# A change to a kernel

A Trainium2 kernel in raw Bass. Each change is traced through the code before it is run; then its result is given, and at the end why.

## The inputs

From the reference program:

~~~python
kernel_name = 'mk_recurrent_d2_jaxref_r8_0e49ab'
~~~

The reference program's inputs, by name, type and shape:

~~~text
L0_attn_x: float32 [4, 1024, 128]
L0_attn_w_attn: float32 [384, 128]
L0_attn_w_proj: float32 [128, 128]
L0_ffn_weight: float32 [128, 128]
L0_ffn_alpha: float32 [1]
L0_ffn_bias: float32 [128]
L1_attn_W_in: float32 [384, 128]
L1_attn_W_out: float32 [128, 128]
L1_ffn_router_w: float32 [8, 128]
L1_ffn_router_b: float32 [8]
L1_ffn_w1: float32 [8, 512, 128]
L1_ffn_b1: float32 [8, 512]
L1_ffn_w2: float32 [8, 128, 512]
L1_ffn_b2: float32 [8, 128]
L1_ffn_ln_w: float32 [128]
L1_ffn_ln_b: float32 [128]
~~~

## The kernel

This version passes the check below. Parts that the changes do not touch are left out, as marked.

~~~python
from contextlib import ExitStack
import concourse.bass as bass
import numpy as np
from concourse import mybir
F32 = mybir.dt.float32
F16 = mybir.dt.float16
BF16 = mybir.dt.bfloat16
ALU = mybir.AluOpType
ACT = mybir.ActivationFunctionType
AX = mybir.AxisListType
P = 128
B, T, C = 4, 1024, 128
NT = B * T // P
TAUS = T // P
H, D = 16, 8
# ... lines 16 to 19 left out
EPS0 = 1e-5
IL = 4
NEG = -1e30
# ... lines 23 to 30 left out
INV = float(D) ** -0.5
# ... lines 32 to 46 left out
class Tile:
    def __init__(self, t, m):
# ... lines 49 to 52 left out
        self.batch = m % 4
        self.tau = t + m // 4
        self.index = t * 4 + m
        self.exists = not self.static or 0 <= self.index < NT
        self.first = self.static and self.tau == 0
    def before(self, lag):
        return Tile(self.t, self.m - lag)
    def count(self, per, k):
        return self.t * (4 * per) + (self.m * per + k)
class Stage:
    def __init__(self, sem, per=1):
        self.sem, self.per = sem, per
    def wait(self, engine, tile, k=None):
        if tile.static and tile.index < 0:
            return
        k = self.per if k is None else k
        if tile.static and tile.index >= NT:
            tile, k = Tile(TAUS - 1, 3), self.per
        engine.wait_ge(self.sem, tile.count(self.per, k))
# ... lines 72 to 84 left out
def turn(engine, sem):
    engine.sem_inc(sem, 1)
def program(nc, x, proj_w, ffn_w, alpha, bias0, out_w, rope, eye, win_max, win_exp, pair_sel,
            router_w, router_b, cheb_w, cheb_out_w, tri, descend, earlier, slot_tab, experts_w, b1, b2, ln_w, ln_b, out):
    ctx = ExitStack()
    with ctx:
        def sb(name, shape, dt=F32):
            return ctx.enter_context(nc.sbuf_tensor(name, shape, dt))
        def bank(name, shape, dt=F32):
# ... lines 94 to 98 left out
        x_all = sb("x_all", [P, NT, C])
        xn1_all = sb("xn1_all", [P, NT, C])
        xn1t_all = sb("xn1t_all", [P, NT, P])
# ... lines 102 to 105 left out
        rope_sb = sb("rope_sb", [P, TAUS, 2 * D])
        eye_sb = sb("eye_sb", [P, P])
# ... lines 108 to 114 left out
        half_sb = sb("half_sb", [P, 1])
# ... lines 116 to 118 left out
        xn, xnt, xn1, xn1t = (early[:, 4 * P * i:4 * P * i + 4 * P].rearrange("p (b c) -> p b c", b=4) for i in range(4))
# ... lines 120 to 129 left out
        rot = sb("rot", [P, 2, 2, 2 * C])
        xs = sb("xs", [P, 4, 2 * H, 4, D], F16)
# ... lines 132 to 140 left out
        sg = sb("sg", [P, C])
        stats1 = sb("stats1", [P, 4, 6])
        mv1 = sb("mv1", [P, 4, 2])
        rstd1 = sb("rstd1", [P, 4, 2])
# ... lines 145 to 189 left out
        t_ps = bank("t_ps", [P, 4, P])
        y_ps = bank("y_ps", [P, 4, P])
        tb_ps = t_ps[:, :, :].rearrange("p a b -> p (a b)").bitcast(BF16)
        carry = early[0:1, 0:B * ORD * SW].rearrange("p (b w) -> p b w", b=B)
        last_sb = early[:, 0:2 * ORD * SW].rearrange("p (b w) -> p b w", b=2)
        y2, e2, res0, acc0 = (xs[:, i, :, :, :].rearrange("p h s d -> p (h s d)").bitcast(F32).rearrange("p (b c) -> p b c", b=B)
                              for i in range(4))
        cheb = early1[:, :].rearrange("p (m j w) -> p j m w", m=5, j=ORD)
        xin, xg16 = (xs[:, 2 * i:2 * i + 2, :, :, :].rearrange("p b h s d -> p (b h s d)") for i in range(2))
# ... lines 199 to 201 left out
        s1_all = xn1t_all
# ... lines 203 to 205 left out
        gel = [rot[:, i, :, :].rearrange("p a b -> p (a b)") for i in range(2)] + \
# ... lines 207 to 215 left out
        xt_ps = t_ps[:, :, :].rearrange("p a b -> p (a b)").bitcast(F16)
# ... lines 217 to 245 left out
        s_turn_pool, s_turn_dve = sem("s_turn_pool"), sem("s_turn_dve")
        xn_transposed = stage("xn_transposed")
        projected = stage("projected")
        qk_transposed = stage("qk_transposed")
# ... lines 250 to 253 left out
        y_transposed = stage("y_transposed")
        yn_transposed = stage("yn_transposed")
        out_projected = stage("out_projected")
        xn1_transposed = stage("xn1_transposed")
        routed = stage("routed")
        xnt_copied = stage("xnt_copied")
        high_ready = stage("high_ready")
# ... lines 261 to 266 left out
        xn1t_copied = stage("xn1t_copied")
# ... lines 268 to 271 left out
        rotated = stage("rotated", 6)
        gate_in_ready = stage("gate_in_ready")
        y_normed = stage("y_normed", 2)
        gate_steps = stage("gate_steps", 8)
        xn1_ready = stage("xn1_ready")
        logits_ready = stage("logits_ready")
        rstd_ready = stage("rstd_ready", 2)
        parts_doubled = stage("parts_doubled", 2)
        values_kept = stage("values_kept")
        rstd1_ready = stage("rstd1_ready", 2)
        xn1_stored = stage("xn1_stored", 4)
# ... lines 283 to 317 left out
        def _(sp):
            xv = x.rearrange("b (t p) c -> p t b c", p=P)
            xo = x_all[:, :, :].rearrange("p (t b) c -> p t b c", b=B)
            weights = [(wp[:, 0:3 * C], proj_w), (wraw[:, :], ffn_w), (alpha_sb[:, :], alpha), (bias0_sb[:, :], bias0),
                       (wo[:, :], out_w), (rope_sb[:, :, :], rope), (eye_sb[:, :], eye), (rw[:, :], router_w),
# ... lines 323 to 377 left out
                    load_up(i + 2)
                if 0 < i <= PASSES:
                    store(i - 1)
                if c < NT - B:
                    carry_row(c)
                if 0 <= i < PASSES - 2:
                    load_down(i + 2)
            for n in range(TAUS):
                sp.wait_ge(s_result, n + 1)
                sp.dma_start(out.rearrange("b (t p) c -> p t b c", p=P)[:, n, :, :], res[n % 2]).then_inc(s_out[n % 2], 16)
            sp.wait_ge(s_out[0], 16 * TAUS // 2)
            sp.wait_ge(s_out[1], 16 * TAUS // 2)
        @block.gpsimd
        def _(pool):
            pool.dma_start(eye16_sb[:, :], eye).then_inc(s_masks, 16)
            pool.dma_start(eyeb_sb[:, :], eye).then_inc(s_masks, 16)
            pool.dma_start(winm_sb[:, :, :], win_max).then_inc(s_masks, 16)
            pool.dma_start(pair_sb[:, :, :], pair_sel).then_inc(s_masks, 16)
            pool.dma_start(early_sb[:, :], earlier).then_inc(s_masks, 16)
            for b in range(4):
                pool.dma_start(mm_sb[0:W, b, :], win_exp).then_inc(s_masks, 16)
            sent = [0]
            def send(rows):
                for i in range(sent[0], sent[0] + rows):
                    n, k = i // 2, i % 2
                    for g in range(3):
                        if i == 2 * GROUPS[g][0]:
                            pool.wait_ge(s_slots, g + 1)
                    pool.wait_ge(xn1_stored.sem, 4 * (n + 1))
# ... lines 407 to 413 stand in the diff
                    nc.gpsimd.tensor_copy(xn1_all[:, l4.index, :].rearrange("p (a b) -> p a b", b=IL), xn1[:, l4.batch, :].rearrange("p (b a) -> p a b", b=IL)).then_inc(xn1_stored.sem, 1)
                    turn(pool, s_turn_pool)
                    nc.gpsimd.tensor_copy(x16[:, l4.index, 0:C].rearrange("p (a b) -> p a b", b=IL), xn1[:, l4.batch, :].rearrange("p (b a) -> p a b", b=IL)).then_inc(xn1_stored.sem, 1)
# ... lines 417 to 425 stand in the diff
                    turn(pool, s_turn_pool)
                    nc.gpsimd.tensor_copy(vd[:, n.batch, 0, :, :], vd[:, n.batch, 2, :, :]).then_inc(values_kept.sem, 1)
                    send(first)
                    high_ready.wait(pool, n)
                    qk_transposed.wait(pool, n.before(4))
                    turn(pool, s_turn_pool)
                    nc.gpsimd.tensor_copy(xs[:, n.batch, 0:H, 2, :], xs[:, n.batch, 0:H, 0, :]).then_inc(parts_doubled.sem, 1)
                    turn(pool, s_turn_pool)
                    nc.gpsimd.tensor_copy(xs[:, n.batch, H:2 * H, 1, :], xs[:, n.batch, H:2 * H, 0, :]).then_inc(parts_doubled.sem, 1)
                if head.exists:
                    stats_ready.wait(pool, head)
                    turn(pool, s_turn_pool)
# ... lines 438 to 443 stand in the diff
                    blocks = bass.ds(l3.index * 2, 2)
                    weights_split.wait(pool, l3.before(1))
                    turn(pool, s_turn_pool)
                    nc.gpsimd.tensor_copy(split_sb[:, :, 0, :], experts_sb[:, blocks, :]).then_inc(weights_split.sem, 1)
                    weights_split.wait(pool, l3, 1)
                    turn(pool, s_turn_pool)
                    nc.gpsimd.tensor_tensor(split_sb[:, :, 1, :], experts_sb[:, blocks, :], split_sb[:, :, 0, :], ALU.subtract).then_inc(weights_split.sem, 1)
                    weights_split.wait(pool, l3, 2)
# ... lines 452 to 462 stand in the diff
                    after(pool, s_pass_done, i - 1)
                    nc.gpsimd.tensor_tensor(hid[i % 2][:, 1, f, :], gel[f], hid[i % 2][:, 0, f, :], ALU.subtract).then_inc(s_low, 1)
            def gather(n):
                for b in range(B):
                    for k in range(2):
                        nc.gpsimd.indirect_dma_start(yg[:, 2 * (B * n + b) + k, :], None, ybuf,
                                                     bass.IndirectOffsetOnAxis(ap=slots[:, k, B * n + b:B * n + b + 1], axis=0)).then_inc(s_gathered[n], 16)
            def deviation(n):
                pool.wait_ge(s_spread, B * (n + 1))
                nc.gpsimd.tensor_tensor(rstd2[:, n % 2, 0, :], mv2[:, n % 2, :, 1], eps2_sb[:, :], ALU.add).then_inc(s_rstd2, 1)
                pool.wait_ge(s_rstd2, 2 * n + 1)
                nc.gpsimd.tensor_tensor(rstd2[:, n % 2, 1, :], rstd2[:, n % 2, 0, :], half_sb[:, 0:1].to_broadcast([P, B]), ALU.pow).then_inc(s_rstd2, 1)
            for n in range(8):
                step(Tile(0, n))
            with pool.Fori(2, 6) as t:
                for k in range(4):
                    step(Tile(t, k))
            pool.wait_ge(s_zeroed, 16 * BLOCKS)
            for n in range(8):
                step(Tile(6, n), 2, 1)
            step(Tile(TAUS, 0), 2, 1)
            step(Tile(TAUS, 1), 0, 1)
            step(Tile(TAUS, 2))
            step(Tile(TAUS, 3))
            send(10)
            step(Tile(TAUS, 4))
            send(6)
            step(Tile(TAUS, 5))
            send(2 * NT - sent[0])
            for i in range(PASSES):
                low_parts(i)
            pool.wait_ge(s_rows_out[0], 16 * ((PASSES + 1) // 2))
            pool.wait_ge(s_rows_out[1], 16 * (PASSES // 2))
            for n in range(5):
                gather(n)
            for n in range(TAUS):
                deviation(n)
                if n + 5 < TAUS:
                    gather(n + 5)
        @block.scalar
        def _(act):
            def step(head):
                n, l2, l3, l4 = (head.before(i) for i in (1, 3, 4, 6))
                def exponentials(j):
                    scored.wait(act, l2, j + 1)
                    weighted.wait(act, l2.before(1), j + 1)
                    nc.scalar.activation(pexp[:, j, :, :], e_ps[j % 2][:, :, :], ACT.Exp,
                                         scale=float(D) ** -0.5).then_inc(exp_ready.sem, 1)
                if l3.exists:
                    gate_in_ready.wait(act, l3)
                    gate_steps.wait(act, l3.before(1), 1)
                    nc.scalar.activation(ez[:, :], z[:, l3.batch, :], ACT.Tanh, scale=0.5).then_inc(gate_exp_ready.sem, 1)
# ... lines 515 to 531 stand in the diff
                        for a in range(2):
# ... lines 533 to 543 stand in the diff
                    yn_transposed.wait(act, l3)
                    out_projected.wait(act, l3.before(1))
                    nc.scalar.copy(ynt[:, :], t_ps[:, 3, :]).then_inc(ynt_copied.sem, 1)
                if l2.exists:
                    exponentials(3)
                if n.exists:
                    scored.wait(act, n.before(4))
                    qk_copied.wait(act, n.before(4))
                    nc.scalar.copy(kt[:, n.batch, :, 0:W], kt[:, n.batch, :, P:W + P]).then_inc(qk_copied.sem, 1) if not n.first else \
                        nc.scalar.copy(kt[:, n.batch, :, 0:W], kt[:, n.batch, :, 0:W]).then_inc(qk_copied.sem, 1)
                    qk_transposed.wait(act, n)
                    nc.scalar.copy(qt[:, n.batch, :, :], q_ps[:, 0:NG, :]).then_inc(qk_copied.sem, 1)
                    qk_copied.wait(act, n, 1)
                    nc.scalar.copy(kt[:, n.batch, :, W:W + P], q_ps[:, NG:2 * NG, :]).then_inc(qk_copied.sem, 1)
                if l2.exists:
                    weighted.wait(act, l2)
                    y_transposed.wait(act, l2.before(1))
                    nc.scalar.copy(yts[:, :], y_ps[:, 0:2, :].rearrange("p a b -> p (a b)")).then_inc(yt_copied.sem, 1)
            act.wait_ge(s_cleared, 1)
            nc.scalar.activation(ez[:, 0:1], ones_sb[:, 0:1], ACT.Exp)
            act.wait_ge(s_values_cleared, 2)
            pipeline(act, step, 6)
            act.wait_ge(s_late_weights, 16 * 9)
            nc.scalar.mul(w_in[:, 0:2 * C], w_in[:, 0:2 * C], INV * R1).then_inc(s_scaled, 1)
            act.wait_ge(s_chosen, 3)
            nc.scalar.activation(rs[:, 5, :], rs[:, 4, :], ACT.Exp).then_inc(s_route_exp, 1)
            act.wait_ge(s_late_weights, 16 * 9)
            weighted.wait(act, Tile(TAUS, 0))
            values_kept.wait(act, Tile(TAUS, 0))
            def v_copy(c):
                act.wait_ge(s_projected2, c + 1)
                after(act, s_keys, keys_steps(c - 1) if c > 1 else 0)
                nc.scalar.copy(vs[:, c % 2, :], p_ps[:, 2 * C:3 * C]).then_inc(s_v_copied, 1)
# ... lines 577 to 585 left out
            def last_copy(c):
# ... lines 587 to 589 left out
                act.wait_ge(xn1_stored.sem, 4 * NT)
                if c >= 2:
                    act.wait_ge(s_carry[(c - 2) % B], 16 * ((c - 2) // B + 1))
                nc.scalar.copy(last_sb[96:P, c % 2, 0:3 * SW], cc_ps[0][96:P, 0:3 * SW])
                nc.scalar.copy(last_sb[96:P, c % 2, 3 * SW:5 * SW], cc_ps[1][96:P, 0:2 * SW]).then_inc(s_carry_copied, 1)
            def oc_copy(c):
                act.wait_ge(s_oc_transposed, c + 1)
                after(act, s_projected_out, c)
                nc.scalar.copy(oct_[:, :], o_ps).then_inc(s_oc_copied, 1)
# ... lines 599 to 612 left out
            def rows_copy(i):
# ... lines 614 to 617 left out
                nc.scalar.copy(xg16[:, i % 2, :, :].rearrange("p s t -> p (s t)"), xt_ps).then_inc(s_rows_copied, 1)
            def y_copy(i):
# ... lines 620 to 623 left out
                nc.scalar.copy(ysb[:, i % 2, :, :], d_ps[i % 2]).then_inc(s_y_copied, 1)
# ... lines 625 to 650 left out
            def cw_copy(n):
                act.wait_ge(s_cw_transposed, n + 1)
                after(act, s_bias_summed, n - 1)
                nc.scalar.copy(cwt[:, n % 2, :, :], m_ps[n % 2][0:E, :, :]).then_inc(s_cw_copied, 1)
# ... lines 655 to 662 left out
        def _(pe):
            pe.wait_ge(s_ternary_steps, 1)
            pe.wait_ge(s_cleared, 1)
            nc.tensor.matmul(t_ps[:, 0, 0:1], ones_sb[:, :], wsum[:, 0:1], start=True, stop=True).then_inc(s_abs_summed, 1)
# ... lines 667 to 682 left out
            def window(n, j):
                c = j // 2
                ps = m_ps[j % 2]
                maxima_ready.wait(pe, n.before(1), 3 + j) if j < 2 else maxima_ready.wait(pe, n, j - 1)
# ... lines 687 to 702 left out
            def offsets(n, j):
# ... lines 704 to 706 left out
                exp_ready.wait(pe, n.before(1), 3 + j) if j < 2 else exp_ready.wait(pe, n, j - 1)
# ... lines 708 to 726 left out
            def weigh(n, j):
# ... lines 728 to 730 left out
                after(pe, s_counts_read, counted[0])
                yt_copied.wait(pe, n.before(1))
                for part in range(3):
                    for i in range(2):
                        g = 2 * gg + i
                        o = y_ps[VW * g:VW * g + VW, jp, :]
                        v = vd[:, n.batch, :, jp * NG + g, :]
                        w = pexp[:, j, i, :]
                        if part == 0:
                            nc.tensor.matmul(o, v[:, 1, :], w[:, 0:P], start=True, stop=True, skip_group_check=True)
                        elif part == 1:
                            if not n.first:
                                nc.tensor.matmul(o[:, 0:W], v[:, 0, :], w[:, P:P + W], start=False, stop=True, skip_group_check=True)
                        else:
                            last = nc.tensor.matmul(o[:, W:P], v[:, 2, :], w[:, P + W:2 * P], start=False, stop=True, skip_group_check=True)
                last.then_inc(weighted.sem, 1)
            def step(head):
                n, l1, l2, l3, l4 = (head.before(i) for i in (1, 2, 3, 4, 6))
                if l1.exists:
                    window(l1, 0)
                    window(l1, 1)
                if l2.exists:
                    offsets(l2, 0)
                if l1.exists:
                    max_scores(l1, 0)
                    max_scores(l1, 1)
                if l2.exists:
                    scores(l2, 0)
                logits_ready.wait(pe, l4.before(1))
# ... lines 760 to 768 stand in the diff
                if l2.exists:
                    offsets(l2, 1)
                    scores(l2, 1)
                    weigh(l2, 0)
                if n.exists:
                    xnt_copied.wait(pe, n)
# ... lines 775 to 781 stand in the diff
                    nc.tensor.transpose(t_ps[:, 3, :], yts[:, P:2 * P], eye_sb[:, :]).then_inc(y_transposed.sem, 1)
                if l1.exists:
                    window(l1, 2)
                    window(l1, 3)
                if l2.exists:
                    offsets(l2, 2)
                if l1.exists:
                    max_scores(l1, 2)
                    max_scores(l1, 3)
                if l2.exists:
# ... lines 792 to 797 stand in the diff
                if n.exists:
                    rotated.wait(pe, n)
                    parts_doubled.wait(pe, n)
                    high_ready.wait(pe, n)
                    qk_copied.wait(pe, l1)
                    if n.static and n.index == 0:
                        pe.wait_ge(s_masks, 16 * 9)
                    for i in range(2 * NG):
                        last = nc.tensor.transpose(q_ps[:, i, :], xs[:, n.batch, 4 * i:4 * i + 4, :, :].rearrange("p h s d -> p (h s d)"),
                                                   eye16_sb[:, :])
                    last.then_inc(qk_transposed.sem, 1)
                if l4.exists:
                    xnt_copied.wait(pe, n)
                    xn1t_copied.wait(pe, l4)
                    ynt_copied.wait(pe, l3)
                    nc.tensor.matmul(t_ps[:, 1, 0:8], xn1t[:, l4.batch, :], rw[:, :], start=True, stop=True).then_inc(routed.sem, 1)
                if l3.exists:
                    ynt_copied.wait(pe, l3)
                    rotated.wait(pe, n, 3)
                    values_placed.wait(pe, n)
                    gate_in_ready.wait(pe, n)
                    nc.tensor.matmul(p_ps[:, 0:C], ynt[:, :], wo[:, :], start=True, stop=True).then_inc(out_projected.sem, 1)
                if l2.exists:
                    scores(l2, 3)
                if l1.exists:
                    maxima_ready.wait(pe, l1)
                    ynt_copied.wait(pe, l3)
                    for c in range(2):
                        last = nc.tensor.transpose(tb_ps[0:NPAIR, c * P:c * P + P], mneg[:, l1.batch, c, :], eyeb_sb[:, :])
# ... lines 827 to 846 left out
            def project(c):
# ... lines 848 to 850 left out
                pe.wait_ge(xn1_stored.sem, 4 * (c + 1))
                nc.tensor.matmul(p_ps[:, 0:3 * C], xn1t_all[:, c, :], w_in[:, :], start=True, stop=True).then_inc(s_projected2, 1)
# ... lines 853 to 858 left out
            def transpose_out(c):
# ... lines 860 to 863 left out
                nc.tensor.transpose(o_ps, oc[:, :], eye_sb[:, :]).then_inc(s_oc_transposed, 1)
# ... lines 865 to 926 left out
            def bias_terms(n):
                after(pe, s_cw_copied, n - 1)
                for b in range(B):
                    last = nc.tensor.transpose(m_ps[n % 2][0:E, b, :], cw[:, B * n + b, :], eye_sb[:, :])
# ... lines 931 to 941 left out
        def _(dve):
            nc.vector.memset(ones_sb[:, :], 1.0)
            nc.vector.memset(half_sb[:, :], -0.5)
            nc.vector.memset(onesb_sb[:, :], 1.0)
            nc.vector.memset(ms[:, :, :, :], 0.0)
            nc.vector.memset(zero_sb[:, :], 0.0)
            for k, v in enumerate((-R2, -0.625 * C5 ** 0.5, -0.5 * C4 ** 0.5)):
                nc.vector.memset(shift[:, k:k + 1], v)
            nc.vector.memset(xs[:, :, :, 3, :], 0.0)
            nc.vector.memset(kt[:, :, :, 0:W], 0.0)
            nc.vector.memset(mm_sb[W:P, :, :], 0.0)
            nc.vector.memset(hide_sb[:, :, :], NEG).then_inc(s_cleared, 1)
            nc.vector.memset(vd[:, :, :, :, :], 0.0).then_inc(s_values_cleared, 1)
            dve.wait_ge(s_values_cleared, 1)
            nc.vector.memset(vd[0:W, :, :, :, 8:9], 1.0)
            nc.vector.memset(vd[W:P, :, :, :, 17:18], 1.0).then_inc(s_values_cleared, 1)
            dve.wait_ge(s_weights, 16 * 9)
            nc.vector.tensor_reduce(wsum[:, 0:1], wraw[:, :], AX.X, ALU.add, apply_absolute_value=True).then_inc(s_ternary_steps, 1)
            dve.wait_ge(s_abs_summed, 1)
            nc.vector.tensor_scalar(wsum[:, 1:2], t_ps[:, 0, 0:1], 1.0 / (C * C), 0.7, ALU.mult, ALU.mult).then_inc(s_ternary_steps, 1)
            dve.wait_ge(s_ternary_steps, 2)
            nc.vector.tensor_scalar(wneg[:, :], wraw[:, :], -1.0, wsum[:, 1:2], ALU.mult, ALU.is_gt).then_inc(s_ternary_steps, 1)
            dve.wait_ge(s_ternary_steps, 3)
            nc.vector.scalar_tensor_tensor(wneg[:, :], wraw[:, :], wsum[:, 1:2], wneg[:, :], ALU.is_gt, ALU.subtract).then_inc(s_ternary_steps, 1)
            dve.wait_ge(s_ternary_steps, 4)
            nc.vector.tensor_scalar(wp[:, 3 * C:4 * C], wneg[:, :], alpha_sb[:, 0:1], None, ALU.mult).then_inc(s_ternary_steps, 1)
            def maxima(n, j):
                max_scored.wait(dve, n, j + 1)
                max_transposed.wait(dve, n.before(4))
# ... lines 971 to 984 stand in the diff
                    turn(dve, s_turn_dve)
                    nc.vector.bn_stats(stats[:, head.batch, :], x_all[:, head.index, :]).then_inc(stats_ready.sem, 1)
                    stats_ready.wait(dve, head, 1)
# ... lines 988 to 993 stand in the diff
                    qk = p_ps[:, 0:2 * C].rearrange("p (h e f) -> p h e f", e=2, f=D // 2)
                    ra = rot[:, r, 0, :].rearrange("p (h d) -> p h d", d=D)
                    rbt = rot[:, r, 1, :].rearrange("p (h e f) -> p h e f", e=2, f=D // 2)
                    cos = rope_sb[:, n.tau, 0:D].unsqueeze(1).to_broadcast([P, 2 * H, D])
                    high_ready.wait(dve, n.before(2))
                    nc.vector.tensor_tensor(ra, p_ps[:, 0:2 * C].rearrange("p (h d) -> p h d", d=D), cos, ALU.mult).then_inc(rotated.sem, 1)
# ... lines 1000 to 1011 stand in the diff
                    y_normed.wait(dve, l3, 1)
                    nc.vector.tensor_tensor(yn[:, :].rearrange("p (i a d) -> p i a d", a=2, d=D), yv[:, :, :, 0:8],
                                            rden[:, :].rearrange("p (i a) -> p i a", a=2).unsqueeze(3).to_broadcast([P, NPAIR, 2, D]),
                                            ALU.mult).then_inc(y_normed.sem, 1)
                if l1.exists:
                    maxima(l1, 2)
                if n.exists:
                    high_ready.wait(dve, n)
                    rv = rot[:, r, 0, :].rearrange("p (h d) -> p h d", d=D)
                    nc.vector.tensor_tensor(xs[:, n.batch, 0:H, 1, :], rv[:, 0:H, :], xs[:, n.batch, 0:H, 0, :], ALU.subtract).then_inc(rotated.sem, 1)
                    nc.vector.tensor_tensor(xs[:, n.batch, H:2 * H, 2, :], rv[:, H:2 * H, :], xs[:, n.batch, H:2 * H, 0, :], ALU.subtract).then_inc(rotated.sem, 1)
                if l3.exists:
                    gate_exp_ready.wait(dve, l3)
                    nc.vector.scalar_tensor_tensor(gd[:, :], ez[:, :], 1.0, z[:, l3.batch, :], ALU.add, ALU.mult).then_inc(gate_steps.sem, 1)
                if l1.exists:
                    maxima(l1, 3)
                if l3.exists:
                    out_projected.wait(dve, l3)
                    gate_steps.wait(dve, l3, 1)
                    nc.vector.scalar_tensor_tensor(sg[:, :], p_ps[:, 0:C], 0.5, gd[:, :], ALU.mult, ALU.mult).then_inc(gate_steps.sem, 1)
                    gate_steps.wait(dve, l3, 2)
                    nc.vector.tensor_tensor(x_all[:, l3.index, :], x_all[:, l3.index, :], sg[:, :], ALU.add).then_inc(gate_steps.sem, 1)
                    gate_steps.wait(dve, l3, 3)
                    turn(dve, s_turn_dve)
                    nc.vector.bn_stats(stats1[:, l3.batch, :], x_all[:, l3.index, :]).then_inc(gate_steps.sem, 1)
                if l1.exists:
                    max_transposed.wait(dve, l1)
                    scored.wait(dve, l1.before(4))
                    if l1.static:
                        dve.wait_ge(s_masks, 16 * 9)
                    mt = tb_ps[0:NPAIR, 0:2 * P].rearrange("p (c a q) -> p a c q", c=2, a=2)
                    for a in range(2):
                        nc.vector.tensor_copy(mm_sb[W + 32 * a:W + 32 * a + NPAIR, l1.batch, :].rearrange("p (r c q) -> p r c q", r=2, c=2),
                                              mt[:, a, :, :].unsqueeze(1).to_broadcast([NPAIR, 2, 2, W])).then_inc(maxima_placed.sem, 1)
                if head.exists:
                    rstd_ready.wait(dve, head)
                    xn_transposed.wait(dve, head.before(4))
                    nc.vector.tensor_scalar(xn[:, head.batch, :], x_all[:, head.index, :], mv[:, head.batch, 0:1], rstd[:, head.batch, 1:2],
                                            ALU.subtract, ALU.mult).then_inc(xn_ready.sem, 1)
                if l4.exists:
                    routed.wait(dve, l4)
                    max_transposed.wait(dve, l1)
                    nc.vector.tensor_tensor(logits[:, l4.index, :], t_ps[:, 1, 0:8], rb[:, :], ALU.add).then_inc(logits_ready.sem, 1)
                if l3.exists:
# ... lines 1056 to 1069 stand in the diff
                ins.then_inc(s_route_steps, 1)
                dve.wait_ge(s_route_steps, route[0])
            def wide(ap, n=NT):
                return ap.unsqueeze(2).to_broadcast([P, n, E])
            def choose(g):
                lo, hi = GROUPS[g]
                n = hi - lo
                a, b, c = (scr[:, i, 0:n, :] for i in range(3))
                logits_ready.wait(dve, Tile((hi - 1) // 4, (hi - 1) % 4))
                dve.wait_ge(s_late_weights, 16 * 9)
                left = logits[:, lo:hi, :]
                for k in range(2):
                    link(nc.vector.tensor_reduce(rs[:, 2 * k, lo:hi], left, AX.X, ALU.max))
                    link(nc.vector.tensor_tensor(a, left, wide(rs[:, 2 * k, lo:hi], n), ALU.is_equal))
                    link(nc.vector.tensor_tensor(b, a, desc_sb[:, :].unsqueeze(1).to_broadcast([P, n, E]), ALU.mult))
                    link(nc.vector.tensor_reduce(rs[:, 1, lo:hi], b, AX.X, ALU.max))
                    link(nc.vector.tensor_tensor(rt[:, k, lo:hi, :], b, wide(rs[:, 1, lo:hi], n), ALU.is_equal))
                    if k == 0:
                        link(nc.vector.scalar_tensor_tensor(c, rt[:, 0, lo:hi, :], -3e38, logits[:, lo:hi, :], ALU.mult, ALU.add))
                        left = c
                link(nc.vector.tensor_tensor(rs[:, 4, lo:hi], rs[:, 2, lo:hi], rs[:, 0, lo:hi], ALU.subtract))
                nc.vector.tensor_tensor(ms[:, g, 0:n, :], rt[:, 0, lo:hi, :], rt[:, 1, lo:hi, :], ALU.add).then_inc(s_chosen, 1)
            steps = tab_sb[:, 0:E * E].rearrange("p (a b) -> p a b", b=E)
            lower = tab_sb[:, E * E:2 * E * E].rearrange("p (a b) -> p a b", b=E)
            passes = tab_sb[0:1, 2 * E * E:TCOLS]
            def place(g):
                lo, hi = GROUPS[g]
                n = hi - lo
                base = rn[:, 0, :] if g else steps[:, :, 0]
                dve.wait_ge(s_counted, g + 1)
                nc.vector.tensor_tensor(pos[:, 0:n + 1, :], count_ps[:, 0:(n + 1) * E].rearrange("p (n e) -> p n e", e=E),
                                        base.unsqueeze(1).to_broadcast([P, n + 1, E]), ALU.add).then_inc(s_counts_read, 1)
                dve.wait_ge(s_counts_read, g + 1)
                for k in range(2):
                    link(nc.vector.tensor_tensor(scr[:, k, 0:n, :], pos[:, 0:n, :], rt[:, k, lo:hi, :], ALU.mult))
                    link(nc.vector.tensor_reduce(rs[:, k, lo:hi], scr[:, k, 0:n, :], AX.X, ALU.add))
                nc.vector.tensor_copy(slots[:, :, lo:hi], rs[:, 0:2, lo:hi]).then_inc(s_slots, 1)
                link(nc.vector.tensor_copy(rn[:, 0, :], pos[:, n, :]))
            def owners():
# ... lines 1109 to 1111 left out
                link(nc.vector.tensor_reduce(rn[:, 1, :], cells, AX.X, ALU.add))
                link(nc.vector.tensor_tensor(cells, rn[:, 1, :].unsqueeze(1).to_broadcast([P, E, E]), lower, ALU.mult))
                link(nc.vector.tensor_reduce(rn[:, 2, :], cells, AX.X, ALU.add))
                link(nc.vector.tensor_tensor(rn[:, 2, :], rn[:, 2, :], rn[:, 1, :], ALU.add))
                link(nc.vector.tensor_scalar(rn[:, 1, :], rn[:, 1, :], -1.0, float(E), ALU.mult, ALU.add))
                link(nc.vector.tensor_tensor(flat, rn[0:1, 2, :].unsqueeze(1).to_broadcast([1, PASSES, E]),
                                             passes.unsqueeze(2).to_broadcast([1, PASSES, E]), ALU.is_le))
                link(nc.vector.tensor_reduce(rk[0:1, 0:PASSES], flat, AX.X, ALU.add))
                link(nc.vector.tensor_scalar(owner[:, 0, :], rk[0:1, 0:PASSES], float(E - 1), None, ALU.min))
                link(nc.vector.tensor_tensor(flat, flat, rn[0:1, 1, :].unsqueeze(1).to_broadcast([1, PASSES, E]), ALU.mult))
                link(nc.vector.tensor_reduce(rk[0:1, PASSES:2 * PASSES], flat, AX.X, ALU.add))
                nc.vector.tensor_tensor(owner[:, 1, :], rk[0:1, PASSES:2 * PASSES], passes, ALU.add).then_inc(s_owner, 1)
# ... lines 1124 to 1146 left out
            def weights_of_two():
                dve.wait_ge(s_route_exp, 1)
                link(nc.vector.tensor_scalar(rs[:, 6, :], rs[:, 5, :], 1.0, None, ALU.add))
                link(nc.vector.reciprocal(rs[:, 7, :], rs[:, 6, :]))
                link(nc.vector.tensor_tensor(rs[:, 6, :], rs[:, 5, :], rs[:, 7, :], ALU.mult))
                link(nc.vector.tensor_tensor(rt[:, 0, :, :], rt[:, 0, :, :], wide(rs[:, 7, :]), ALU.mult))
                link(nc.vector.tensor_tensor(rt[:, 1, :, :], rt[:, 1, :, :], wide(rs[:, 6, :]), ALU.mult))
                link(nc.vector.tensor_tensor(cw[:, :, :], rt[:, 0, :, :], rt[:, 1, :, :], ALU.add))
# ... lines 1155 to 1160 left out
            def cheb_keys(c):
# ... lines 1162 to 1170 left out
                done(nc.vector.tensor_scalar(t[:, 3, :, 0:C], poly[:, 2, :, :], -R4, None, ALU.add), False)
                done(nc.vector.scalar_tensor_tensor(t[:, 2, :, 0:C], poly[:, 0, :, :], -0.75 * C3, t[:, 0, :, 0:C], ALU.add, ALU.mult), False)
                done(nc.vector.scalar_tensor_tensor(t[:, 4, :, 0:C], poly[:, 1, :, :], -0.078125 * C5, t[:, 0, :, 0:C], ALU.add, ALU.mult))
                after(dve, s_summed, c - 1)
                done(nc.vector.tensor_tensor(sums[:, :, 0:C], t[:, :, 1, 0:C], vs[:, c % 2, :].unsqueeze(1).to_broadcast([P, ORD, C]), ALU.mult), False)
                done(nc.vector.tensor_reduce(sums[:, :, C:SW], t[:, :, 1, 0:C].rearrange("p j (h d) -> p j h d", d=D), AX.X, ALU.add), c >= B)
                if c >= B:
                    dve.wait_ge(s_carry[c % B], 16 * (c // B))
                    done(nc.vector.tensor_tensor(kv[0:1, c % 2, :], kv[0:1, c % 2, :], carry[0:1, c % B, :], ALU.add), False)
                done(nc.vector.tensor_reduce(t[:, :, 0, C:SW], t[:, :, 0, 0:C].rearrange("p j (h d) -> p j h d", d=D), AX.X, ALU.add), False)
                assert at[0] == keys_steps(c + 1)
            def cheb_out(c):
# ... lines 1183 to 1191 left out
                done(nc.vector.tensor_tensor(pr[:, 0:3, :], q[:, 0:3, :], cc_ps[0][:, 0:3 * SW].rearrange("p (j w) -> p j w", w=SW), ALU.mult), False)
                done(nc.vector.tensor_tensor(pr[:, 3:5, :], q[:, 3:5, :], cc_ps[1][:, 0:2 * SW].rearrange("p (j w) -> p j w", w=SW), ALU.mult))
                done(nc.vector.tensor_tensor(pr[:, 0:2, :], pr[:, 0:2, :], pr[:, 2:4, :], ALU.add))
                done(nc.vector.tensor_tensor(nd[:, :], pr[:, 0, :], pr[:, 1, :], ALU.add))
                done(nc.vector.tensor_tensor(nd[:, :], nd[:, :], pr[:, 4, :], ALU.add))
                done(nc.vector.tensor_scalar(dn[:, 0, :], nd[:, C:SW], 1e-7, None, ALU.add))
                done(nc.vector.reciprocal(dn[:, 1, :], dn[:, 0, :]))
                after(dve, s_oc_transposed, c)
                done(nc.vector.tensor_tensor(oc[:, :].rearrange("p (h d) -> p h d", d=D), nd[:, 0:C].rearrange("p (h d) -> p h d", d=D),
                                             dn[:, 1, :].unsqueeze(2).to_broadcast([P, H, D]), ALU.mult))
# ... lines 1202 to 1213 left out
            def combine(n):
                a, m = acc[n % 2], mv2[:, n % 2, :, :]
                dve.wait_ge(s_bias_summed, n + 1)
                nc.vector.tensor_tensor(a, xn1_all[:, B * n:B * n + B, :], d_ps[n % 2], ALU.add).then_inc(s_biased, 1)
                dve.wait_ge(s_biased, n + 1)
                dve.wait_ge(s_gathered[n], 16 * 2 * B)
                for k in range(2):
                    for b in range(B):
# ... lines 1222 to 1224 left out
                        nc.vector.scalar_tensor_tensor(a[:, b, :], yg[:, 2 * t + k, :], rs[:, 7 - k, t:t + 1], a[:, b, :],
                                                       ALU.mult, ALU.add).then_inc(s_mixed, 1)
# ... lines 1227 to 1232 left out
            def gate(n):
# ... lines 1234 to 1240 left out
                for b in range(B):
                    last = nc.vector.tensor_scalar(y2[:, b, :], a[:, b, :], m[:, b, 0:1], rstd2[:, n % 2, 1, b:b + 1], ALU.subtract, ALU.mult)
                done(last)
                done(nc.vector.tensor_tensor(y2[:, :, :], y2[:, :, :], lnw_sb[:, :].unsqueeze(1).to_broadcast([P, B, C]), ALU.mult))
                done(nc.vector.tensor_tensor(y2[:, :, :], y2[:, :, :], lnb_sb[:, :].unsqueeze(1).to_broadcast([P, B, C]), ALU.add))
                after(dve, s_out[n % 2], 16 * (n // 2))
                done(nc.vector.tensor_tensor(r, y2[:, :, :], s1_all[:, B * n:B * n + B, :], ALU.mult))
                dve.wait_ge(s_tanh, n + 1)
                done(nc.vector.scalar_tensor_tensor(r, e2[:, :, :], 1.0, r, ALU.add, ALU.mult))
                nc.vector.tensor_tensor(r, r, x_all[:, B * n:B * n + B, :], ALU.add).then_inc(s_result, 1)
# ... lines 1251 to 1257 left out
def constants():
    import numpy as np
    inv = (1.0 / np.float32(10000.0) ** (np.arange(0, D, 2, dtype=np.float32) / np.float32(D))).astype(np.float32)
    ang = np.outer(np.arange(T, dtype=np.float32), inv).astype(np.float32)
    cos, sin = np.cos(ang), np.sin(ang)
    rope = np.concatenate([cos, cos, sin, -sin], 1).astype(np.float32).reshape(TAUS, P, 2 * D).transpose(1, 0, 2)
    q, k = np.arange(W)[:, None], np.arange(W)[None, :]
    before, own = np.where(k >= q, 0, NEG), np.where(k <= q, 0, NEG)
    win_max = np.tile(np.concatenate([before, own], 1)[:, None, :], (2, NG, 1))
    win_exp = np.concatenate([own.T, before.T, before.T, own.T], 1)
# ... lines 1268 to 1277 left out
            "earlier": np.triu(np.ones((P, P), f), 1), "slot_tab": np.tile(tab.astype(f), (P, 1))}
def kernel(L0_attn_x, L0_attn_w_attn, L0_attn_w_proj, L0_ffn_weight, L0_ffn_alpha, L0_ffn_bias, L1_attn_W_in,
# ... lines 1280 to 1284 left out
    order = [(4 * g + 2 * jp + a) * D + d for jp in range(2) for g in range(NG) for a in range(2) for d in range(D)]
    w_attn = np.asarray(L0_attn_w_attn)
    runs = np.arange(C).reshape(-1, IL).T.reshape(-1)
# ... lines 1288 to 1317 left out
~~~

## The check

Each version is built for the chip and then run in the instruction-level simulator with its race detector on. The run must end, and the outputs must be finite and agree with the reference within bounds. A version can fail by a data race, a semaphore race, a deadlock, NaN or inf, wrong values, a read of memory that it has not written, or a refusal by the build. The simulator fills memory that was never written with NaN and refuses most reads of bytes that still belong to an earlier tile.

## Change 1, to the kernel above

~~~diff
--- before.py
+++ after.py
@@ -407,7 +407,7 @@
                     nc.gpsimd.indirect_dma_start(xbuf, bass.IndirectOffsetOnAxis(ap=slots[:, k, n:n + 1], axis=0), x16[:, n, :], None).then_inc(s_scattered, 16)
                 sent[0] += rows
             def step(head, first=0, second=0):
-                n, l3, l4 = (head.before(i) for i in (1, 4, 6))
+                n, l3, l5, l4 = (head.before(i) for i in (1, 4, 5, 6))
                 if l4.exists:
                     xn1_ready.wait(pool, l4)
                     turn(pool, s_turn_pool)
@@ -417,9 +417,6 @@
                     xn1_stored.wait(pool, l4, 2)
                     turn(pool, s_turn_pool)
                     nc.gpsimd.tensor_tensor(x16[:, l4.index, C:2 * C], xn1_all[:, l4.index, :], x16[:, l4.index, 0:C], ALU.subtract).then_inc(xn1_stored.sem, 1)
-                    xn1t_copied.wait(pool, l4)
-                    turn(pool, s_turn_pool)
-                    nc.gpsimd.tensor_copy(xn1t_all[:, l4.index, :], xn1t[:, l4.batch, :]).then_inc(xn1_stored.sem, 1)
                 if n.exists:
                     weighted.wait(pool, n.before(4))
                     values_placed.wait(pool, n.before(4))
@@ -438,6 +435,10 @@
                     nc.gpsimd.tensor_scalar(rstd[:, head.batch, 0:1], mv[:, head.batch, 1:2], EPS0, None, ALU.add).then_inc(rstd_ready.sem, 1)
                     rstd_ready.wait(pool, head, 1)
                     nc.gpsimd.tensor_tensor(rstd[:, head.batch, 1:2], rstd[:, head.batch, 0:1], half_sb[:, 0:1], ALU.pow).then_inc(rstd_ready.sem, 1)
+                if l4.exists:
+                    xn1t_copied.wait(pool, l4)
+                    turn(pool, s_turn_pool)
+                    nc.gpsimd.tensor_copy(xn1t_all[:, l4.index, :], xn1t[:, l4.batch, :]).then_inc(xn1_stored.sem, 1)
                 if l3.exists:
                     if l3.static and l3.index == 0:
                         pool.wait_ge(s_experts, 16 * E)
@@ -452,11 +453,12 @@
                     turn(pool, s_turn_pool)
                     nc.gpsimd.tensor_copy(w16[:, blocks, :, :], split_sb[:, :, :, :]).then_inc(weights_split.sem, 1)
                     send(second)
-                    gate_steps.wait(pool, l3, 8)
+                if l5.exists:
+                    gate_steps.wait(pool, l5, 8)
                     turn(pool, s_turn_pool)
-                    nc.gpsimd.tensor_scalar(rstd1[:, l3.batch, 0:1], mv1[:, l3.batch, 1:2], 1.0 / C, EPS0, ALU.mult, ALU.add).then_inc(rstd1_ready.sem, 1)
-                    rstd1_ready.wait(pool, l3, 1)
-                    nc.gpsimd.tensor_tensor(rstd1[:, l3.batch, 1:2], rstd1[:, l3.batch, 0:1], half_sb[:, 0:1], ALU.pow).then_inc(rstd1_ready.sem, 1)
+                    nc.gpsimd.tensor_scalar(rstd1[:, l5.batch, 0:1], mv1[:, l5.batch, 1:2], 1.0 / C, EPS0, ALU.mult, ALU.add).then_inc(rstd1_ready.sem, 1)
+                    rstd1_ready.wait(pool, l5, 1)
+                    nc.gpsimd.tensor_tensor(rstd1[:, l5.batch, 1:2], rstd1[:, l5.batch, 0:1], half_sb[:, 0:1], ALU.pow).then_inc(rstd1_ready.sem, 1)
             def low_parts(i):
                 for f in range(FB):
                     pool.wait_ge(s_gelu, 2 * (FB * i + f) + 2)
@@ -515,17 +517,23 @@
                 if l2.exists:
                     exponentials(0)
                 xn_transposed.wait(act, n)
-                if l4.exists:
-                    xn1_transposed.wait(act, l4)
-                    routed.wait(act, l4.before(2))
-                    xn1_stored.wait(act, l4.before(2))
-                    nc.scalar.copy(xn1t[:, l4.batch, :], t_ps[:, 0, :]).then_inc(xn1t_copied.sem, 1)
                 if n.exists:
                     projected.wait(act, n.before(4))
                     nc.scalar.copy(xnt[:, n.batch, :], t_ps[:, 1, :]).then_inc(xnt_copied.sem, 1)
                 if l2.exists:
                     exponentials(1)
+                if l4.exists:
+                    xn1_transposed.wait(act, l4)
+                    y_transposed.wait(act, l3)
+                    routed.wait(act, l4.before(2))
+                    xn1_stored.wait(act, l4.before(2))
+                    nc.scalar.copy(xn1t[:, l4.batch, :], t_ps[:, 0, :]).then_inc(xn1t_copied.sem, 1)
                 if n.exists:
+                    rotated.wait(act, n, 4)
+                    qk_transposed.wait(act, n.before(4))
+                    parts_doubled.wait(act, n.before(4))
+                    nc.scalar.copy(xs[:, n.batch, :, 0, :],
+                                   rot[:, n.batch % 2, 0, :].rearrange("p (h d) -> p h d", d=D)).then_inc(high_ready.sem, 1)
                     gate_in_ready.wait(act, n)
                     values_kept.wait(act, n)
                     for blk in range(2):
@@ -533,11 +541,6 @@
                             src = p_ps[W * blk:W * blk + W, 2 * C:3 * C].rearrange("p (i a d) -> p i a d", a=2, d=D)
                             nc.scalar.copy(vd[W * a:W * a + W, n.batch, 1 + blk, :, 9 * a:9 * a + D],
                                            src[:, :, a, :]).then_inc(values_placed.sem, 1)
-                    rotated.wait(act, n, 4)
-                    qk_transposed.wait(act, n.before(4))
-                    parts_doubled.wait(act, n.before(4))
-                    nc.scalar.copy(xs[:, n.batch, :, 0, :],
-                                   rot[:, n.batch % 2, 0, :].rearrange("p (h d) -> p h d", d=D)).then_inc(high_ready.sem, 1)
                 if l2.exists:
                     exponentials(2)
                 if l3.exists:
@@ -760,9 +763,6 @@
                 maxima_placed.wait(pe, l1.before(1))
                 if head.static:
                     ynt_copied.wait(pe, l3.before(1))
-                if l4.exists:
-                    xn1_ready.wait(pe, l4)
-                    nc.tensor.transpose(t_ps[:, 0, :], xn1[:, l4.batch, :], eye_sb[:, :]).then_inc(xn1_transposed.sem, 1)
                 if n.exists:
                     xn_ready.wait(pe, n)
                     nc.tensor.transpose(t_ps[:, 1, :], xn[:, n.batch, :], eye_sb[:, :]).then_inc(xn_transposed.sem, 1)
@@ -775,7 +775,9 @@
                     gate_steps.wait(pe, l3.before(1), 2)
                     nc.tensor.matmul(p_ps[:, :], xnt[:, n.batch, :], wp[:, :], start=True, stop=True).then_inc(projected.sem, 1)
                 xnt_copied.wait(pe, n)
-                xn1t_copied.wait(pe, l4)
+                if l4.exists:
+                    xn1_ready.wait(pe, l4)
+                    nc.tensor.transpose(t_ps[:, 0, :], xn1[:, l4.batch, :], eye_sb[:, :]).then_inc(xn1_transposed.sem, 1)
                 if l3.exists:
                     yt_copied.wait(pe, l3)
                     nc.tensor.transpose(t_ps[:, 2, :], yts[:, 0:P], eye_sb[:, :])
@@ -792,6 +794,7 @@
                     scores(l2, 2)
                     weigh(l2, 1)
                     offsets(l2, 3)
+                xn1t_copied.wait(pe, l4)
                 if l3.exists:
                     y_normed.wait(pe, l3)
                     nc.tensor.transpose(t_ps[:, 3, :], yn[:, :], eye_sb[:, :]).then_inc(yn_transposed.sem, 1)
@@ -971,14 +974,14 @@
                 nc.vector.tensor_reduce(mneg[:, n.batch, j // 2, (j % 2) * NG:(j % 2) * NG + NG], m_ps[j % 2][:, :, :],
                                         AX.X, ALU.max, negate=True).then_inc(maxima_ready.sem, 1)
             def step(head):
-                n, l1, l3, l4 = (head.before(i) for i in (1, 2, 4, 6))
+                n, l1, l3, l5, l4 = (head.before(i) for i in (1, 2, 4, 5, 6))
+                if l1.exists:
+                    maxima(l1, 0)
+                    maxima(l1, 1)
                 if l4.exists:
                     rstd1_ready.wait(dve, l4)
                     nc.vector.tensor_scalar(xn1[:, l4.batch, :], xn1[:, l4.batch, :], rstd1[:, l4.batch, 1:2], None,
                                             ALU.mult).then_inc(xn1_ready.sem, 1)
-                if l1.exists:
-                    maxima(l1, 0)
-                    maxima(l1, 1)
                 if head.exists:
                     if head.static and head.batch == 0 and head.tau < 2:
                         dve.wait_ge(s_x[head.tau], 16)
@@ -988,6 +991,15 @@
                     rstd_ready.wait(dve, head.before(4), 1)
                     turn(dve, s_turn_dve)
                     nc.vector.bn_aggr(mv[:, head.batch, :], stats[:, head.batch, :]).then_inc(stats_ready.sem, 1)
+                if l5.exists:
+                    gate_steps.wait(dve, l5, 5)
+                    xn1_stored.wait(dve, l5.before(4))
+                    xn1_transposed.wait(dve, l5.before(4))
+                    nc.vector.tensor_scalar(xn1[:, l5.batch, :].rearrange("p (b a) -> p a b", b=IL), x_all[:, l5.index, :].rearrange("p (a b) -> p a b", b=IL), mv1[:, l5.batch, 0:1], None, ALU.subtract).then_inc(gate_steps.sem, 1)
+                    gate_steps.wait(dve, l5, 6)
+                    nc.vector.tensor_tensor(sg[:, :], xn1[:, l5.batch, :], xn1[:, l5.batch, :], ALU.mult).then_inc(gate_steps.sem, 1)
+                    gate_steps.wait(dve, l5, 7)
+                    nc.vector.tensor_reduce(mv1[:, l5.batch, 1:2], sg[:, :], AX.X, ALU.add).then_inc(gate_steps.sem, 1)
                 if n.exists:
                     projected.wait(dve, n)
                     r = n.batch % 2
@@ -1000,12 +1012,13 @@
                     for e in range(2):
                         sin = rope_sb[:, n.tau, D + 4 * e:D + 4 * e + 4].unsqueeze(1).to_broadcast([P, 2 * H, D // 2])
                         nc.vector.tensor_tensor(rbt[:, :, e, :], qk[:, :, 1 - e, :], sin, ALU.mult).then_inc(rotated.sem, 1)
+                    rotated.wait(dve, n, 3)
+                    nc.vector.tensor_tensor(rot[:, r, 0, :], rot[:, r, 0, :], rot[:, r, 1, :], ALU.add).then_inc(rotated.sem, 1)
                     gate_steps.wait(dve, n.before(4), 1)
                     nc.vector.tensor_tensor(z[:, n.batch, :], p_ps[:, 3 * C:4 * C], bias0_sb[:, :], ALU.add).then_inc(gate_in_ready.sem, 1)
-                    rotated.wait(dve, n, 3)
-                    nc.vector.tensor_tensor(rot[:, r, 0, :], rot[:, r, 0, :], rot[:, r, 1, :], ALU.add).then_inc(rotated.sem, 1)
                 if l3.exists:
                     y_transposed.wait(dve, l3)
+                    xn1t_copied.wait(dve, l4)
                     yn_transposed.wait(dve, l3.before(1))
                     yv = t_ps[:, 2:4, :].rearrange("p j (g w) -> p (j g) w", w=VW)[:, :, 0:18].rearrange("p i (a e) -> p i a e", a=2)
                     nc.vector.reciprocal(rden[:, :].rearrange("p (i a) -> p i a", a=2), yv[:, :, :, 8]).then_inc(y_normed.sem, 1)
@@ -1056,14 +1069,6 @@
                     gate_steps.wait(dve, l3, 4)
                     turn(dve, s_turn_dve)
                     nc.vector.bn_aggr(mv1[:, l3.batch, :], stats1[:, l3.batch, :]).then_inc(gate_steps.sem, 1)
-                    gate_steps.wait(dve, l3, 5)
-                    xn1_stored.wait(dve, l3.before(4))
-                    xn1_transposed.wait(dve, l3.before(4))
-                    nc.vector.tensor_scalar(xn1[:, l3.batch, :].rearrange("p (b a) -> p a b", b=IL), x_all[:, l3.index, :].rearrange("p (a b) -> p a b", b=IL), mv1[:, l3.batch, 0:1], None, ALU.subtract).then_inc(gate_steps.sem, 1)
-                    gate_steps.wait(dve, l3, 6)
-                    nc.vector.tensor_tensor(sg[:, :], xn1[:, l3.batch, :], xn1[:, l3.batch, :], ALU.mult).then_inc(gate_steps.sem, 1)
-                    gate_steps.wait(dve, l3, 7)
-                    nc.vector.tensor_reduce(mv1[:, l3.batch, 1:2], sg[:, :], AX.X, ALU.add).then_inc(gate_steps.sem, 1)
             route = [0]
             def link(ins):
                 route[0] += 1
~~~

### Trace

1. Hunks in order.
- Pool step: adds `l5` = head-5. The `xn1t_all` copy (4th `xn1_stored` increment) moves below the `rstd` block. `rstd1` moves from `l3` to `l5`.
- ACT: the `xn1t` copy of t_ps[:,0] moves after `exponentials(1)` and gains `y_transposed.wait(act, l3)`. The `high_ready` copy moves before the `vd` copies.
- PE: the `xn1` transpose moves after the projection. `xn1t_copied.wait(pe, l4)` moves to just before the `yn` transpose.
- DVE: `maxima` 0 and 1 go first. Centring, squaring and reducing of `xn1` (`gate_steps` 6-8) move to the next step as `l5`. The rotation sum goes before `z`. `xn1t_copied.wait(dve, l4)` is added.

2. Does the `gate_steps` numbering still hold? One tile gives 8 increments, all from DVE. At head h, tile h-5 gets 6, 7, 8 early, then tile h-4 gets 1 to 5. At head 5, `l5`=0 raises 5 to 8, then `l3`=1 raises 9 to 13. In the loop, head 10 takes tile 5 from 45 to 48, then tile 6 from 49 to 53. At head 36, `l5`=31 takes 253 to 256, and `l3` does not exist. The values stay monotone in tile order, so every counted wait keeps its meaning.

3. Is `sg` overwritten too early? The square of tile h-5 writes `sg` after `gate_steps.wait(dve, l5, 6)`, which covers the x_all add that read it (value 3). Tile h-4 writes `sg` after `gate_steps.wait(dve, l3, 1)`, which is past tile h-5's 8. Both directions are closed.

4. `xn1`, `mv1`, `rstd1` slots (four batches). The centring waits for `xn1_stored` and `xn1_transposed` of `l5.before(4)` = h-9, produced in step h-3. Pool overwrites `rstd1` of tile h-9; its reader signalled `xn1_ready`, and Pool has waited for `xn1_ready` of h-6 in the same step. `bn_aggr` for h-4 overwrites `mv1` of h-8, last read by Pool in step h-3; DVE waited for `rstd1_ready` of h-6. The scaling of `l4` = h-6 needs `rstd1` made by Pool in step h-1, where `l5` = h-6. At head 6 that is tile 0, made by Pool at head 5; at head 37 it is tile 31, made at head 36.

5. Bank of `t_ps`: [P,4,P] fp32 is 2 KiB, one bank, shared with `tb_ps`. Which access could overlap another? PE writes slot 1, and ACT copies it. `xnt_copied.wait(pe, n)` precedes the `xn1` transpose to slot 0, which is followed by the two `yts` transposes. The Trainium skill's PSUM page says any two engines on one bank and quadrant collide, so ACT's read of slot 0 must not meet those writes. `y_transposed.wait(act, l3)` is on the last of them, and matmuls complete in order.

6. The next PE write to that bank is the `yn` transpose, behind `xn1t_copied.wait(pe, l4)` and `y_normed.wait(pe, l3)`. DVE reads slots 2 and 3 only after `xn1t_copied.wait(dve, l4)`, so ACT and DVE do not meet. ACT's `ynt` read follows `yn_transposed`, which follows `y_normed`. The router matmul waits for `ynt_copied`, and DVE reads logits after `max_transposed`. The next step's first write follows `logits_ready`, `maxima_placed` and, when static, `ynt_copied`.

7. The tail of the same bank: at heads 36 and 37 `l3` is past 31, so `Stage.wait` clamps to the final count, already reached at head 35. No `yts` transpose is issued there, so slot 0 has no competing writer. For heads 0 to 5 `l4` is negative and the waits return at once.

8. Can the engines wait in a circle? PE's `xn1` transpose needs `xn1_ready`: DVE gives it after `maxima` 0 and 1, whose scores PE issued earlier. ACT's `xn1t` copy needs `exponentials(1)`, that is `scores(l2, 1)`, issued before the projection. PE then runs `offsets(l2, 2)`, which needs `exp_ready` 1, and `offsets(l2, 3)`, which needs 2; both precede the `xn1t` copy on ACT. Only then does PE wait for `xn1t_copied`. DVE waits there too, after giving `rotated` 4 and `z`. ACT's other waits are `routed` and `xn1_stored` of h-8, from step h-2. No cycle appears.

9. Pool chain: `high_ready(n)` comes from ACT after `rotated` 4, which DVE issues without any Pool work of this step. The delayed `xn1t_all` copy needs only ACT. `gate_steps.wait(pool, l5, 8)` is satisfied early in DVE's same step.

10. Does `send(first)` now ask for rows whose 4th increment comes later in the step? At heads 24 to 31 it sends 3 rows a step: 24 rows by head 31, tile 11, against `l4`=25. By head 33 there are 28 rows, tile 13. `send(10)` reaches tile 18, with tile 29 stored. The data wait is far behind.

11. `send(10)` may also wait for `s_slots`. Now `rstd1` of tile 31 follows it (Pool step 36); before, it preceded it (step 35). DVE step 37 would stall if `place(1)` came only after that. The call sites of `place` and `GROUPS` are left out. Choosing a group needs the logits of its last tile, but that end is not printed either. This remains a residual doubt, not a finding.

12. The move of `high_ready`: formerly it implied that the `vd` copies had read `p_ps`. For n=1, `gate_steps.wait(pe, l3.before(1), 2)` is a no-op; what protects tile 0's `p_ps` values from projection 1? PE waits for `xnt_copied(1)`, an ACT instruction issued after tile 0's `vd` copies, and the skill calls the ScalarE queue strict FIFO. ACT also passed `gate_in_ready.wait(act, n)` before those copies, covering the `z` read. With `l3` present, the output projection waits for `values_placed` and `gate_in_ready` itself.

13. Rotation sum: `rotated.wait(dve, n, 3)` still precedes it, and `p_ps` is not involved. ACT reads `rot` after `rotated` 4, and `xs` reuse keeps `qk_transposed` and `parts_doubled` of n-4. DVE overwrites `rot` only after `high_ready` of n-2. ACT now reads SBUF while DVE reads `p_ps` for `z`; its own `p_ps` read comes after `gate_in_ready`.

14. `xn1t` slots: ACT rewrites the slot of h-10, while `xn1_stored` of h-8 has been waited for, so Pool's late copy is finished. In the postlude, `project` waits for 4*(c+1) and `last_copy` for 4*NT; both still include the copy, the last increment. No operand changed shape or memory, and no space was added.

15. Weighing: the riskiest new access is ACT's read of t_ps[:,0] amid PE's and DVE's use of the bank, closed by `y_transposed.wait(act, l3)`, `xn1t_copied.wait(pe, l4)` and `xn1t_copied.wait(dve, l4)`. The unseen `place` timing is the remaining risk, as a deadlock. A pass is forecast.

Verdict before the run: it passes the check (chance of passing: 83 in 100).

### Result

The version passed the check. It also gave the right result on a Trainium2 chip.

## Why change 1 passed

A near version failed with a data race:

~~~text
PsumBankConflict: PSUM bank conflict (core 0): DVE READ(t_ps) and the earlier Activation READ(t_ps) both use PSUM bank 6, partitions 0-31, and nothing orders them: the earlier instruction is Activation instruction #70 and engine DVE is only synchronized with Activation instructions through #68.
Prior Instruction I-4109 : ACT TensorCopy wait:S[y_transposed]>=3 out=[dt.float32@early_set+1536:[[3072, 128], [1, 128]]] in=[dt.float32@t_ps_set:[[512, 128], [1, 128]]]  update:S[xn1t_copied]++1
Current Instruction I-12132 : DVE Reciprocal wait:S[yn_transposed]>=2 out=[dt.float32@rden_set:[[16, 128], [1, 16]]] in=[dt.float32@t_ps_set+264:[[512, 128], [32, 8], [9, 2]]]  update:S[y_normed]++1
~~~

From that version to this one:

~~~diff
--- before.py
+++ after.py
@@ -1019,4 +1019,5 @@
                 if l3.exists:
                     y_transposed.wait(dve, l3)
+                    xn1t_copied.wait(dve, l4)
                     yn_transposed.wait(dve, l3.before(1))
                     yv = t_ps[:, 2:4, :].rearrange("p j (g w) -> p (j g) w", w=VW)[:, :, 0:18].rearrange("p i (a e) -> p i a e", a=2)
~~~

The place that could break most easily is PSUM bank 6, which holds `t_ps`. The change moves ACT's `nc.scalar.copy(xn1t[:, l4.batch, :], t_ps[:, 0, :])` behind `y_transposed.wait(act, l3)`. DVE's `reciprocal` on `t_ps[:, 2:4, :]` follows `y_transposed.wait(dve, l3)`. Both reads therefore start from the same PE event, and that event orders neither against the other.

The near version lacks only `xn1t_copied.wait(dve, l4)`, and its message names this pair. ACT I-4109 waits for `y_transposed` >= 3 and updates `xn1t_copied`. DVE I-12132 reads at `t_ps_set+264`, which is slot 2, element 8. The count 3 means `l3` is tile 2 and `l4` is tile 0, so the pair belongs to head 6, the first head with an `l4`. The added line makes DVE wait for the copy to complete.

The deciding rule is the Trainium skill's PSUM page: two engines on one bank and quadrant collide, even when both read and the columns differ. The message applies the same rule.

PE's side is closed by `y_transposed.wait(act, l3)` before the copy and `xn1t_copied.wait(pe, l4)` before the `yn` transpose. Versions without those lines are not run.

The trace in hindsight. The forecast was right. Steps 5 and 6 decided it: step 6 names the pair that the near version's message later shows, and the wait that orders it. The recount agrees: `gate_steps` ends at 8 × 32 = 256, and 28 rows are sent by head 33. Step 11 rested on left-out lines, the call sites of `place` and the values of `GROUPS`. The passing run settles its doubt about a stall for this build, and the doubt in step 8 about a circle of waits. The chip run gave the right result too.

To carry over. When a PSUM read moves to another place in an engine's order, list every other engine's access to that bank, reads included. Two engines released by the same semaphore still need an order between them, such as a wait, where both use one PSUM bank and quadrant.
